# A change to a kernel

A Trainium2 kernel in raw Bass. Each change is traced through the code before it is run; then its result is given, and at the end why.

## The kernel

This version passes the check below.

~~~python
from contextlib import ExitStack
import numpy as np
import concourse.bass as bass
from concourse import mybir
F32 = mybir.dt.float32
F16 = mybir.dt.float16
I32 = mybir.dt.int32
ALU = mybir.AluOpType
ACT = mybir.ActivationFunctionType
AX_X = mybir.AxisListType.X
P = 128
BLOCK = 16
GRID_MAX = 6.0
SCALE_FLOOR = 1e-12
LN_EPS = 1e-5
EXPONENT = 0x7F800000
ROUND = 1.5 * 2.0 ** 22
TIES_DOWN = 1.0 - 2.0 ** -22
H_SHRINK = 2.0 ** -5
class Line:
    def __init__(self, sem):
        self.sem, self.count, self.queue = sem, 0, []
    def step(self, run, after=(), mark=True):
        self.count += mark
        self.queue.append((run, [m for m in after if m is not None], mark))
        return (self.sem, self.count) if mark else None
    def load(self, out, in_, sem, total, after=()):
        total[0] += 16
        self.queue.append((lambda e: e.dma_start(out, in_).then_inc(sem, 16), [m for m in after if m is not None], False))
        return (sem, total[0])
    def emit(self, engine):
        reached = {}
        for run, after, mark in self.queue:
            for sem, value in after:
                if reached.get(id(sem), 0) < value:
                    engine.wait_ge(sem, value)
                    reached[id(sem)] = value
            instruction = run(engine)
            if mark:
                instruction.then_inc(self.sem, 1)
def build(nc, x, ctx_kv, g_xattn, g_ffn, Wk, Wv, bv, Wq, bq, Wo, bo, w_gate, w_up, w_down, out):
    NBATCH, SEQ, D = x.shape
    KEYS = ctx_kv.shape[1]
    HID = w_gate.shape[0]
    KD, KH = D // P, HID // P
    TILES = SEQ // P
    NT = NBATCH * TILES
    ROWS = NBATCH * KEYS
    CT = -(-ROWS // P)
    HALF = ROWS // 2
    BANK = 512
    CHUNKS = [(c, min(BANK, HID - c)) for c in range(0, HID, BANK)]
    XBLK, HBLK = D // BLOCK, HID // BLOCK
    SLOTS = 4
    SOFT = float(D) ** -0.5
    assert D == BANK and HID % P == 0 and HALF <= BANK and 2 * HALF == ROWS
    ctx = ExitStack()
    with ctx:
        def sb(name, shape, dt=F32):
            return ctx.enter_context(nc.sbuf_tensor(name, shape, dt))
        def sem(name):
            return ctx.enter_context(nc.semaphore(name))
        wgu_hi = sb("wgu_hi", [P, KD, 2 * HID], F16)
        wgu_lo = sb("wgu_lo", [P, KD, 2 * HID], F16)
        wd = sb("wd", [P, 2 * KH * D], F16)
        wd_hi = wd[:, 0:KH * D].rearrange("p (k n) -> p k n", k=KH)
        wd_lo = wd[:, KH * D:2 * KH * D].rearrange("p (k n) -> p k n", k=KH)
        keyq = sb("keyq", [P, KD, ROWS])
        keyb = sb("keyb", [P, ROWS])
        valo = sb("valo", [P, NBATCH, D])
        ident = sb("ident", [P, P])
        neg_half = sb("neg_half", [P, TILES])
        scal = sb("scal", [P, 16])
        tanh_a, tanh_f = scal[:, 0:1], scal[:, 1:2]
        p_gu, inv_gu, h_fold, h_floor = (scal[:, i:i + 1] for i in (2, 3, 4, 5))
        p_d, inv_d, out_fold = (scal[:, i:i + 1] for i in (6, 7, 8))
        top_gu, top_d, all_gu, all_d = (scal[:, i:i + 1] for i in (9, 10, 11, 12))
        minus_round, plus_round = sb("minus_round", [P, 1]), sb("plus_round", [P, 1])
        neg_inv_gu = scal[:, 13:14]
        bias_rows = sb("bias_rows", [2 * KD, P])
        bias_cols = sb("bias_cols", [P, 2 * KD])
        bq_col, bv_col = bias_cols[:, 0:KD], bias_cols[:, KD:2 * KD]
        bqk_col = sb("bqk_col", [P, KD])
        ring = sb("ring", [P, SLOTS * TILES * D])
        SLOT = TILES * D
        def x_tile(t):
            s = (t // TILES) % SLOTS * SLOT + t % TILES * D
            return ring[:, s:s + D]
        def stage(i):
            return ring[:, i * SLOT:(i + 1) * SLOT].rearrange("p (r n) -> p r n", r=KD)
        stage_a, stage_b, w_T = stage(1), stage(2), stage(3)
        valo_raw = ring[:, 2 * SLOT:2 * SLOT + CT * D].rearrange("p (r n) -> p r n", r=CT)
        wd32 = wd[:, :].bitcast(F32)
        ctx_nat = wd32[:, 0:CT * D].rearrange("p (r n) -> p r n", r=CT)
        ctx_T = wd32[:, CT * D:CT * D + KD * ROWS].rearrange("p (k n) -> p k n", k=KD)
        vo = wd32[:, 0:KD * D].rearrange("p (k n) -> p k n", k=KD)
        arena = sb("arena", [P, 2 * KH * D])
        taken = [0]
        def cut(n):
            taken[0] += n
            assert taken[0] <= 2 * KH * D
            return arena[:, taken[0] - n:taken[0]]
        h_buf = [None, cut(HID)]
        h_q = cut(HID)
        hT = [[cut(HID // 2).bitcast(F16).rearrange("p (k n) -> p k n", k=KH) for _ in range(2)] for _ in range(2)]
        down_raw = arena[:, 0:taken[0]].rearrange("p (r n) -> p r n", r=KD)
        silu = [cut(BANK) for _ in range(2)]
        h_buf[0] = cut(HID)
        h_v, h_c = cut(HID), cut(HID)
        assert CT * D <= 2 * SLOT - HID
        h_early = {1: ring[:, 4 * SLOT - HID:4 * SLOT], 2: ring[:, 2 * SLOT:2 * SLOT + HID]}
        def h_of(t):
            return h_early[t] if t in h_early else h_buf[t % 2]
        xn1 = sb("xn1", [P, TILES, D])
        xnT = [sb(f"xnT{i}", [P, KD, P]) for i in range(2)]
        prob = sb("prob", [P, TILES, KEYS])
        probT = sb("probT", [KEYS, TILES * P])
        xwork = sb("xwork", [P, 3 * D])
        x_v, x_c, x_q = (xwork[:, i * D:(i + 1) * D] for i in range(3))
        xT = [[sb(f"xT{i}{part}", [P, KD, P], F16) for part in ("hi", "lo")] for i in range(2)]
        stats1 = sb("stats1", [P, TILES, 6])
        mv1 = sb("mv1", [P, TILES, 2])
        rstd1 = sb("rstd1", [P, TILES])
        stats2 = sb("stats2", [P, 6])
        mv2 = sb("mv2", [P, 2])
        rstd2 = sb("rstd2", [P, 1])
        neg_top = sb("neg_top", [P, TILES])
        den = sb("den", [P, TILES])
        rden = sb("rden", [P, TILES])
        x_s, x_r = sb("x_s", [P, XBLK]), sb("x_r", [P, XBLK])
        h_s, h_r = sb("h_s", [P, HBLK]), sb("h_r", [P, HBLK])
        NWB = 2 * KH * XBLK
        gu_s, gu_r = xwork[:, 0:NWB], xwork[:, NWB:2 * NWB]
        NDB = KD * HBLK
        d_s, d_r = sb("d_s", [P, NDB]), sb("d_r", [P, NDB])
        bo_rows = sb("bo_rows", [P, D])[:, :]
        bank = [ctx.enter_context(nc.psum_tensor(f"bank{i}", [P, BANK], F32)) for i in range(8)]
        gate_ps, up_ps = bank[0:2], bank[2:4]
        down_ps, att_ps = bank[4], bank[5]
        turn_ps = bank[6:8]
        pe, act, dve, pool, sp = (Line(sem(f"done_{n}")) for n in ("pe", "act", "dve", "pool", "sp"))
        loads = [0]
        def load(out_, in_, name, after=()):
            return sp.load(out_, in_, sem(name), [0], after)
        bank_free = {}
        def blocks(ap):
            return ap.rearrange("p (b k) -> p b k", k=BLOCK)
        def spread(ap):
            n = ap.shape[1]
            return ap.rearrange("p (b k) -> p b k", k=1).broadcast_to([P, n, BLOCK])
        turns, turn_banks = [0], (6, 7)
        weight_turns, weight_banks = [0], (2, 3, 4)
        def turn(sources, ready, count=turns, banks=turn_banks):
            b = banks[count[0] % len(banks)]
            count[0] += 1
            at = bank[b]
            n = sum(s.shape[0] for s in sources)
            col = 0
            for i, s in enumerate(sources):
                rows = s.shape[0]
                def run(e, s=s, rows=rows, col=col):
                    return e.transpose(at[0:s.shape[1], col:col + rows], s, ident[0:rows, 0:rows])
                done = pe.step(run, after=[ident_ready] + list(ready) + bank_free.get(b, []), mark=(i == len(sources) - 1))
                col += rows
            return b, at[:, 0:n], done
        def high_part(src, done, hi, free=(), factor=None):
            if factor is None:
                return act.step(lambda e: e.copy(hi, src), after=[done] + list(free))
            return act.step(lambda e: e.activation(hi, src, ACT.Copy, scale=factor), after=[done] + list(free))
        def low_part(b, src, high, hi, lo, free=(), factor=None):
            if factor is None:
                n = dve.step(lambda e: e.tensor_tensor(lo, src, hi, ALU.subtract), after=[high] + list(free))
            else:
                n = dve.step(lambda e: e.scalar_tensor_tensor(lo, src, factor, hi, ALU.mult, ALU.subtract), after=[high] + list(free))
            bank_free[b] = [high, n]
            return high, n
        def split(b, src, done, hi, lo, free=(), factor=None):
            return low_part(b, src, high_part(src, done, hi, free, factor), hi, lo, free, factor)
        def block_tops(src, s, after):
            return dve.step(lambda e: e.tensor_reduce(s, blocks(src), axis=AX_X, op=ALU.max, apply_absolute_value=True), after=after)
        def block_scales(s, r, floor, after):
            a = dve.step(lambda e: e.tensor_scalar(s, s, 1.0 / GRID_MAX, floor, ALU.mult, ALU.max), after=after)
            b = dve.step(lambda e: e.reciprocal(r, s), after=[a])
            return dve.step(lambda e: e.tensor_scalar(r, r, TIES_DOWN, None, ALU.mult), after=[b])
        def times_blocks(line, dst, src, s, after):
            return line.step(lambda e: e.tensor_tensor(blocks(dst), blocks(src), spread(s), ALU.mult), after=after)
        def rounding(v, c, after):
            a = dve.step(lambda e: e.tensor_scalar(c.bitcast(I32), v.bitcast(I32), EXPONENT, None, ALU.bitwise_and), after=after)
            return dve.step(lambda e: e.tensor_scalar(c, c, 1.0, ROUND, ALU.max, ALU.mult), after=[a])
        def exponents(v, c, after):
            a = dve.step(lambda e: e.tensor_scalar(c.bitcast(I32), v.bitcast(I32), EXPONENT, None, ALU.bitwise_and), after=after)
            return act.step(lambda e: e.activation(c, c, ACT.Relu, scale=ROUND, bias=minus_round[:, :]), after=[a, minus_ready])
        def round_negated(v, c, after):
            a = dve.step(lambda e: e.scalar_tensor_tensor(v, c, ROUND, v, ALU.add, ALU.add), after=after)
            return dve.step(lambda e: e.scalar_tensor_tensor(v, c, ROUND, v, ALU.add, ALU.subtract), after=[a])
        def round_to_grid(v, c, after, line=dve):
            a = line.step(lambda e: e.tensor_tensor(v, v, c, ALU.add), after=after)
            return line.step(lambda e: e.tensor_tensor(v, v, c, ALU.subtract), after=[a])
        a = pool.step(lambda e: e.memset(ident[:, :], 0.0))
        ident_ready = pool.step(lambda e: e.affine_select(
            out=ident[:, :], in_=ident[:, :], compare_op=ALU.not_equal, fill=1.0, base=0,
            pattern=[[-1, P]], channel_multiplier=1), after=[a])
        half_ready = pool.step(lambda e: e.memset(neg_half[:, :], -0.5))
        minus_ready = pool.step(lambda e: e.memset(minus_round[:, :], -ROUND))
        plus_ready = pool.step(lambda e: e.memset(plus_round[:, :], ROUND))
        ctx_rows = ctx_kv.rearrange("b s d -> (b s) d")
        whole = ROWS // P
        by_rows = lambda w: w.rearrange("(r p) d -> p r d", p=P)
        kq_loaded = [[load(at[:, r, :], w[r * P:(r + 1) * P, :], f"ld_{name}{r}") for at, w, name in ((stage_a, Wk, "wk"), (stage_b, Wq, "wq"))]
                     for r in range(KD)]
        small = [load(bias_rows[0:KD, :], bq.rearrange("(r p) -> r p", p=P), "ld_bq"),
                 load(bias_rows[KD:2 * KD, :], bv.rearrange("(r p) -> r p", p=P), "ld_bv")]
        xs_loaded = [None] * NBATCH
        x_sems = [sem(f"ld_x{i}") for i in range(SLOTS)]
        x_totals = [[0] for _ in range(SLOTS)]
        x_rows = x.rearrange("b (r p) d -> b p r d", p=P)
        out_rows = out.rearrange("b (r p) d -> b p r d", p=P)
        st_sems = [sem(f"st_x{i}") for i in range(SLOTS)]
        st_totals = [[0] for _ in range(SLOTS)]
        def load_x(b, after=()):
            s = b % SLOTS
            dst = ring[:, s * SLOT:(s + 1) * SLOT].rearrange("p (r d) -> p r d", r=TILES)
            xs_loaded[b] = sp.load(dst, x_rows[b], x_sems[s], x_totals[s], after)
        pairs = []
        for j in range(KH // 2):
            pairs += [[(0, 2 * j), (0, 2 * j + 1)], [(1, 2 * j), (1, 2 * j + 1)]]
        if KH % 2:
            pairs.append([(0, KH - 1), (1, KH - 1)])
        gu_src = (w_gate, w_up)
        gu_loaded = []
        for j, ((m0, r0), (m1, r1)) in enumerate(pairs):
            if j == 1:
                ctx_loaded = [
                    load(ctx_nat[:, 0:whole, :], ctx_rows[0:whole * P, :].rearrange("(r p) d -> p r d", p=P), "ld_ctx"),
                    load(ctx_nat[0:ROWS - whole * P, whole, :], ctx_rows[whole * P:ROWS, :], "ld_ctx_tail"),
                ]
            if j == 4:
                load_x(0)
                small += [load(bo_rows, bo.rearrange("(a d) -> a d", a=1).broadcast_to([P, D]), "ld_bo"),
                          load(tanh_a, g_xattn.rearrange("(a d) -> a d", a=1).broadcast_to([P, 1]), "ld_ga"),
                          load(tanh_f, g_ffn.rearrange("(a d) -> a d", a=1).broadcast_to([P, 1]), "ld_gf")]
            base = 2 * j * D
            if m0 == m1:
                gu_loaded.append([load(arena[:, base:base + 2 * D].rearrange("p (r d) -> p r d", r=2),
                                       by_rows(gu_src[m0])[:, r0:r0 + 2, :], f"ld_gu{j}")])
            else:
                gu_loaded.append([load(arena[:, base + i * D:base + (i + 1) * D],
                                       gu_src[m][r * P:(r + 1) * P, :], f"ld_gu{j}_{i}")
                                  for i, (m, r) in enumerate(pairs[j])])
        def copy_out(src, dst, after, b, scale=None, bias=None):
            if scale is None and bias is None:
                m = act.step(lambda e: e.copy(dst, src), after=after)
            elif bias is None:
                m = act.step(lambda e: e.mul(dst, src, scale), after=after)
            else:
                m = act.step(lambda e: e.activation(dst, src, ACT.Identity, bias=bias), after=after)
            bank_free[b] = [m]
            return m
        mm_banks = [0]
        def product(shape, pairs_, after, b=None):
            if b is None:
                b = mm_banks[0] % 2
                mm_banks[0] += 1
            at = bank[b][0:shape[0], 0:shape[1]]
            for i, (l, r) in enumerate(pairs_):
                done = pe.step(lambda e, l=l, r=r, i=i: e.matmul(at, l, r, start=(i == 0), stop=(i == len(pairs_) - 1)),
                               after=list(after) + bank_free.get(b, []), mark=(i == len(pairs_) - 1))
            return b, at, done
        def transposed(nat, ready, free):
            out_ = []
            for r in range(KD):
                b, at, done = turn([nat[:, r, k * P:(k + 1) * P] for k in range(KD)], ready)
                out_.append(copy_out(at.rearrange("p (k n) -> p k n", k=KD), w_T[:, :, r * P:(r + 1) * P], [done] + list(free), b))
            return out_
        QK_BANKS = (0, 1, 5, 4)
        def attention_setup():
            nonlocal key_ready
            qk, done = [], None
            for r in range(KD):
                for m in range(KD):
                    done = pe.step(lambda e, r=r, m=m: e.matmul(bank[QK_BANKS[m]][:, 0:D], stage_a[:, r, m * P:(m + 1) * P], stage_b[:, r, :], start=(r == 0), stop=(r == KD - 1)),
                                   after=kq_loaded[r], mark=(r == KD - 1))
                    if r == KD - 1:
                        qk.append(copy_out(bank[QK_BANKS[m]][:, 0:D], w_T[:, m, :], [done], QK_BANKS[m]))
                yield
            b, at, bias_turned = turn([bias_rows[:, :]], small[0:2])
            bias_ready = copy_out(at, bias_cols[:, :], [bias_turned], b)
            wo_loaded = load(stage_b, by_rows(Wo), "ld_wo", after=[done])
            b = mm_banks[0] % 2
            mm_banks[0] += 1
            for m in range(KD):
                for r in range(KD):
                    done = pe.step(lambda e, b=b, m=m, r=r: e.matmul(bank[b][:, m:m + 1], stage_a[:, r, m * P:(m + 1) * P], bq_col[:, r:r + 1], start=(r == 0), stop=(r == KD - 1)),
                                   after=[bias_ready] + bank_free.get(b, []), mark=(r == KD - 1))
            bqk = copy_out(bank[b][:, 0:KD], bqk_col[:, :], [done], b)
            wv_loaded = load(stage_a, by_rows(Wv), "ld_wv", after=[done])
            ctx_done = []
            for r in range(CT):
                rows = min(P, ROWS - r * P)
                b, at, done = turn([ctx_nat[0:rows, r, k * P:(k + 1) * P] for k in range(KD)], ctx_loaded)
                ctx_done.append(copy_out(at.rearrange("p (k n) -> p k n", k=KD), ctx_T[:, :, r * P:r * P + rows], [done], b))
            ctx_nat_read = done
            yield
            key = []
            for m in range(KD):
                for j in range(2):
                    b, at, done = product([P, HALF], [(w_T[:, k, m * P:(m + 1) * P], ctx_T[:, k, j * HALF:(j + 1) * HALF]) for k in range(KD)], qk + ctx_done)
                    key.append(copy_out(at, keyq[:, m, j * HALF:(j + 1) * HALF], [done], b, scale=SOFT))
                yield
            key_mm = done
            for j in range(2):
                b, at, done = product([P, HALF], [(bqk_col[:, k:k + 1].broadcast_to([P, P]), ctx_T[:, k, j * HALF:(j + 1) * HALF]) for k in range(KD)], [bqk])
                key.append(copy_out(at, keyb[:, j * HALF:(j + 1) * HALF], [done], b, scale=SOFT))
            key_ready = key
            yield
            wo_T = transposed(stage_b, [wo_loaded], [key_mm])
            wo_read = wo_T[-1]
            yield
            vo_done = []
            for m in range(KD):
                b, at, done = product([P, D], [(stage_a[:, r, m * P:(m + 1) * P], w_T[:, r, :]) for r in range(KD)], [wv_loaded] + wo_T)
                vo_done.append(copy_out(at, vo[:, m, :], [done, ctx_nat_read], b))
                yield
            load_x(1, [done])
            bo_s = dve.step(lambda e: e.tensor_scalar(bo_rows, bo_rows, tanh_a, None, ALU.mult), after=[tanhs[0], small[2]])
            b, at, done = product([P, D], [(bv_col[:, r:r + 1].broadcast_to([P, P]), w_T[:, r, :]) for r in range(KD)], [bias_ready])
            yield
            row = dve.step(lambda e, at=at: e.scalar_tensor_tensor(bo_rows, at, tanh_a, bo_rows, ALU.mult, ALU.add), after=[done, bo_s])
            bank_free[b] = [row]
            w_T_read = done
            n = 0
            for r in range(CT):
                rows = min(P, ROWS - r * P)
                b, at, done = product([rows, D], [(ctx_T[:, k, r * P:r * P + rows], vo[:, k, :]) for k in range(KD)], vo_done, 5 if r >= CT - 2 else None)
                yield
                m = dve.step(lambda e, r=r, at=at, rows=rows: e.scalar_tensor_tensor(valo_raw[0:rows, r, :], at, tanh_a[0:rows, :], bo_rows[0:rows, :], ALU.mult, ALU.add),
                             after=[done, row, w_T_read, wo_read])
                bank_free[b] = [m]
                while n < NBATCH and (n + 1) * KEYS <= r * P + rows:
                    if n < WIDE_FROM:
                        move_values(n, m)
                    else:
                        to_move.append((n, m))
                    n += 1
            setup_mm.append(done)
        def move_values(n, made):
            valo_ready[n], row = [], n * KEYS
            while row < (n + 1) * KEYS:
                q, o = divmod(row, P)
                k = min(P - o, (n + 1) * KEYS - row)
                d0 = row - n * KEYS
                valo_ready[n].append(load(valo[d0:d0 + k, n, :], valo_raw[o:o + k, q, :], f"mv_valo{n}_{q}",
                                          after=[made] + (list(wide_read.values()) if n >= WIDE_FROM else [])))
                row += k
        key_ready, valo_ready, to_move = None, {}, []
        WIDE_FROM = NBATCH - 4
        setup_mm = []
        att = {}
        def ln1_stats(b):
            st = [dve.step(lambda e, i=i: e.bn_stats(stats1[:, i, :], x_tile(b * TILES + i)), after=[xs_loaded[b]] + att.get("xn_read", [])) for i in range(TILES)]
            ag = [dve.step(lambda e, i=i: e.bn_aggr(mv1[:, i, :], stats1[:, i, :]), after=[st[i]]) for i in range(TILES)]
            a = pool.step(lambda e: e.tensor_scalar(mv1[:, :, 1], mv1[:, :, 1], LN_EPS, None, ALU.add), after=ag[-1:])
            att["rstd"] = pool.step(lambda e: e.tensor_tensor(rstd1[:, :], mv1[:, :, 1], neg_half[:, :], ALU.pow), after=[a, half_ready])
        def ln1_apply(b):
            r = att["rstd"]
            att["xn"] = [dve.step(lambda e, i=i: e.tensor_scalar(xn1[:, i, :], x_tile(b * TILES + i), mv1[:, i, 0:1], rstd1[:, i:i + 1], ALU.subtract, ALU.mult), after=[r] + att.get("xn_read", []) + [down_read.get(0)])
                         for i in range(TILES)]
            att["xn_read"] = []
            att["scores"] = []
        def att_turn(i):
            b, at, done = turn([xn1[:, i, k * P:(k + 1) * P] for k in range(KD)], [att["xn"][i]])
            att["xn_read"].append(done)
            free = att.get(("xnT_read", i % 2))
            att[("xnT", i % 2)] = copy_out(at.rearrange("p (k n) -> p k n", k=KD), xnT[i % 2][:, :, :], [done, free], b)
        def att_scores(b, i):
            for k in range(KD):
                done = pe.step(lambda e, k=k: e.matmul(att_ps[:, i * KEYS:(i + 1) * KEYS], xnT[i % 2][:, k, :], keyq[:, k, b * KEYS:(b + 1) * KEYS],
                                                       start=(k == 0), stop=(k == KD - 1)),
                               after=[att[("xnT", i % 2)]] + key_ready + bank_free.get(5, []), mark=(k == KD - 1))
            att[("xnT_read", i % 2)] = done
            att["scores"].append(done)
        def att_softmax(b):
            sc = att_ps[:, 0:TILES * KEYS].rearrange("p (i n) -> p i n", i=TILES)
            kb = keyb[:, b * KEYS:(b + 1) * KEYS].rearrange("p (a n) -> p a n", a=1).broadcast_to([P, TILES, KEYS])
            a = dve.step(lambda e: e.tensor_tensor(prob[:, :, :], sc, kb, ALU.add), after=att["scores"] + att.get("prob_read", []) + [att.get("rden")])
            bank_free[5] = [a]
            m = dve.step(lambda e: e.tensor_reduce(neg_top[:, :], prob[:, :, :], axis=AX_X, op=ALU.max, negate=True), after=[a])
            ex = [act.step(lambda e, i=i: e.activation(prob[:, i, :], prob[:, i, :], ACT.Exp, bias=neg_top[:, i:i + 1]), after=[m]) for i in range(TILES)]
            att["prob"] = ex
        def att_sums():
            s = dve.step(lambda e: e.tensor_reduce(den[:, :], prob[:, :, :], axis=AX_X, op=ALU.add), after=att["prob"])
            att["rden"] = dve.step(lambda e: e.reciprocal(rden[:, :], den[:, :]), after=[s] + att.get("x1", [])[-1:])
        def att_probT():
            for i in range(TILES):
                done = pe.step(lambda e, i=i: e.transpose(att_ps[0:KEYS, i * P:(i + 1) * P], prob[:, i, :], ident[:, :]),
                               after=att["prob"] + bank_free[5], mark=(i == TILES - 1))
            att["prob_read"] = [done]
            att["probT"] = copy_out(att_ps[0:KEYS, :], probT[:, :], [done] + att.get("probT_read", []), 5)
        def att_values(b, i, at=5):
            done = pe.step(lambda e: e.matmul(bank[at][:, 0:D], probT[:, i * P:(i + 1) * P], valo[0:KEYS, b, :], start=True, stop=True),
                           after=[att["probT"]] + valo_ready[b] + bank_free[at])
            att["probT_read"] = [done]
            xt = x_tile(b * TILES + i)
            m = dve.step(lambda e: e.scalar_tensor_tensor(xt, bank[at][:, 0:D], rden[:, i:i + 1], xt, ALU.mult, ALU.add), after=[done, att["rden"], att["xn"][i]])
            bank_free[at] = [m]
            if i == 0:
                att["x1"] = []
            att["x1"].append(m)
            x1_ready[b * TILES + i] = m
        x1_ready = {}
        def top_power(s, scaled, top, every, power, inv, after):
            a = dve.step(lambda e: e.tensor_reduce(top, s[:, 0:scaled], axis=AX_X, op=ALU.max), after=after)
            rest = dve.step(lambda e: e.tensor_reduce(every, s[:, scaled:], axis=AX_X, op=ALU.max), after=after)
            a = dve.step(lambda e: e.scalar_tensor_tensor(top, top, GRID_MAX, every, ALU.mult, ALU.max), after=[a, rest])
            m = pool.step(lambda e: e.partition_all_reduce(every, top, P, bass.bass_isa.ReduceOp.max), after=[a])
            a = dve.step(lambda e: e.tensor_scalar(power, every, 2.0 ** -30, None, ALU.max), after=[m])
            a = dve.step(lambda e: e.tensor_scalar(power.bitcast(I32), power.bitcast(I32), EXPONENT, None, ALU.bitwise_and), after=[a])
            return dve.step(lambda e: e.reciprocal(inv, power), after=[a])
        wide_read = {}
        gu_top, gu_q, gu_v, gu_split, gu_turned = {}, {}, {}, {}, {}
        def chunk(j):
            return arena[:, 2 * j * D:2 * (j + 1) * D], slice(2 * j * XBLK, 2 * (j + 1) * XBLK)
        def wide_c(j):
            i = WIDE_FROM + 2 * (j % 2)
            return valo[:, i:i + 2, :].rearrange("p a n -> p (a n)")
        def gu_tops(j):
            src, bl = chunk(j)
            gu_top[j] = block_tops(src, gu_s[:, bl], gu_loaded[j])
        def gu_power():
            a = top_power(gu_s, 2 * len(gu_v) * XBLK, top_gu, all_gu, p_gu, inv_gu, [gu_top[len(pairs) - 1]])
            dve.step(lambda e: e.tensor_scalar(neg_inv_gu, inv_gu, -1.0, None, ALU.mult), after=[a])
            dve.step(lambda e: e.tensor_scalar(h_fold, inv_gu, H_SHRINK, None, ALU.mult), after=[a])
            return dve.step(lambda e: e.tensor_scalar(h_floor, inv_gu, inv_gu, SCALE_FLOOR / H_SHRINK, ALU.mult, ALU.mult), after=[a])
        def gu_divide(j):
            src, bl = chunk(j)
            a = block_scales(gu_s[:, bl], gu_r[:, bl], SCALE_FLOOR, [gu_top[j]])
            gu_v[j] = times_blocks(pool, src, src, gu_r[:, bl], [a])
        def gu_exponents(j):
            src, bl = chunk(j)
            gu_v[j] = exponents(src, wide_c(j), [gu_v[j], wide_read.get(j % 2)])
        def gu_round(j):
            src, bl = chunk(j)
            gu_v[j] = wide_read[j % 2] = round_negated(src, wide_c(j), [gu_v[j]])
            gu_q[j] = times_blocks(pool, src, src, gu_s[:, bl], [gu_v[j]])
        def gu_turn(n):
            j, i = divmod(n, 2)
            src = arena[:, n * D:(n + 1) * D]
            b, at, gu_turned[j] = turn([src[:, k * P:(k + 1) * P] for k in range(KD)], [gu_q[j]], weight_turns, weight_banks)
            m, r = pairs[j][i]
            cols = slice(m * HID + r * P, m * HID + (r + 1) * P)
            at = at.rearrange("p (k n) -> p k n", k=KD)
            in_banks.append((b, at, high_part(at, gu_turned[j], wgu_hi[:, :, cols], [p_ready], neg_inv_gu), (m, r)))
        def gu_low():
            while in_banks:
                b, at, high, (m, r) = in_banks.pop(0)
                cols = slice(m * HID + r * P, m * HID + (r + 1) * P)
                gu_split[(m, r)] = low_part(b, at, high, wgu_hi[:, :, cols], wgu_lo[:, :, cols], [p_ready], neg_inv_gu)
        in_banks = []
        d_top, d_v, d_q, d_split, d_turned = {}, {}, {}, [], {}
        def down_load():
            for r in range(KD):
                last = ((r + 1) * HID - 1) // (2 * D)
                d_loaded[r] = load(down_raw[:, r, :], w_down[r * P:(r + 1) * P, :], f"ld_wd{r}", after=[gu_turned[last]])
        d_loaded = {}
        def down_tops(r):
            d_top[r] = block_tops(down_raw[:, r, :], d_s[:, r * HBLK:(r + 1) * HBLK], [d_loaded[r]])
        def down_power():
            a = top_power(d_s, len(d_v) * HBLK, top_d, all_d, p_d, inv_d, [d_top[KD - 1]])
            a = dve.step(lambda e: e.tensor_scalar(out_fold, p_gu, p_gu, 1.0 / H_SHRINK, ALU.mult, ALU.mult), after=[a])
            return dve.step(lambda e: e.tensor_scalar(out_fold, out_fold, p_d, tanh_f, ALU.mult, ALU.mult), after=[a, tanhs[1]])
        def down_c(r):
            return xn1[:, :, :].rearrange("p i n -> p (i n)")[:, 0:HID] if r == 0 else (h_c, h_v)[r % 2]
        def down_divide(r):
            bl = slice(r * HBLK, (r + 1) * HBLK)
            a = block_scales(d_s[:, bl], d_r[:, bl], SCALE_FLOOR, [d_top[r]])
            d_v[r] = times_blocks(pool, down_raw[:, r, :], down_raw[:, r, :], d_r[:, bl], [a])
        def down_exponents(r):
            c = down_c(r)
            free = att["xn_read"] if r == 0 else [down_read.get(r - 2), gu_turned[len(pairs) - 1]]
            a = exponents(down_raw[:, r, :], c, [d_v[r]] + free)
            d_v[r] = act.step(lambda e: e.activation(c, c, ACT.Identity, bias=plus_round[:, :]), after=[a, plus_ready])
        def down_round(r):
            src, c = down_raw[:, r, :], down_c(r)
            a = down_read[r] = round_to_grid(src, c, [d_v[r]], (dve, pool)[r % 2])
            d_q[r] = times_blocks(pool, src, src, d_s[:, r * HBLK:(r + 1) * HBLK], [a])
        down_read = {}
        down_turns, down_turn_banks = [0], (4, 6, 7)
        def groups():
            return [range(k, min(k + 4, KH)) for k in range(0, KH, 4)]
        def down_turn(r, g):
            ks = groups()[g]
            b, at, done = turn([down_raw[:, r, k * P:(k + 1) * P] for k in ks], [d_q[r]], down_turns, down_turn_banks)
            d_split.extend(split(b, at.rearrange("p (k n) -> p k n", k=len(ks)), done,
                                 wd_hi[:, ks[0]:ks[-1] + 1, r * P:(r + 1) * P], wd_lo[:, ks[0]:ks[-1] + 1, r * P:(r + 1) * P], setup_mm, factor=inv_d))
            d_turned[(r, g)] = done
        ff = {}
        def x_stats(t):
            a = dve.step(lambda e: e.bn_stats(stats2[:, :], x_tile(t)), after=[x1_ready[t]])
            a = dve.step(lambda e: e.bn_aggr(mv2[:, :], stats2[:, :]), after=[a])
            a = pool.step(lambda e: e.tensor_scalar(mv2[:, 1:2], mv2[:, 1:2], LN_EPS, None, ALU.add), after=[a])
            ff["rstd"] = pool.step(lambda e: e.tensor_tensor(rstd2[:, :], mv2[:, 1:2], neg_half[:, 0:1], ALU.pow), after=[a, half_ready])
        def x_scales(t):
            a = dve.step(lambda e: e.tensor_scalar(x_v, x_tile(t), mv2[:, 0:1], rstd2[:, 0:1], ALU.subtract, ALU.mult),
                         after=[ff["rstd"], ff.get("xq"), gu_q[len(pairs) - 1]])
            ff["x_r"] = block_scales(x_s[:, :], x_r[:, :], SCALE_FLOOR, [block_tops(x_v, x_s[:, :], [a])])
        def x_divide():
            a = times_blocks(dve, x_v, x_v, x_r[:, :], [ff["x_r"]])
            ff["x_c"] = rounding(x_v, x_c, [a])
        def x_round():
            a = round_to_grid(x_v, x_c, [ff["x_c"]])
            ff["xq"] = times_blocks(pool, x_q, x_v, x_s[:, :], [a, ff.get("xq_read")])
        def x_turn(t):
            b, at, done = turn([x_q[:, k * P:(k + 1) * P] for k in range(KD)], [ff["xq"]])
            ff["xq_read"] = done
            free = [ff.get(("gu_mm", t - 2))]
            ff[("xT", t)] = split(b, at.rearrange("p (k n) -> p k n", k=KD), done, xT[t % 2][0][:, :, :], xT[t % 2][1][:, :, :], free)
        def gate_up(t, c, m):
            c0, n = CHUNKS[c]
            par = (t * len(CHUNKS) + c) % 2
            hi, lo = xT[t % 2]
            b = 2 * m + par
            cols = slice(m * HID + c0, m * HID + c0 + n)
            weights = [mark for r in range(c0 // P, (c0 + n) // P) for mark in gu_split[(m, r)]]
            terms = []
            for k in range(KD):
                terms += [(hi[:, k, :], wgu_hi[:, k, cols]), (hi[:, k, :], wgu_lo[:, k, cols]), (lo[:, k, :], wgu_hi[:, k, cols])]
            for i, (l, r) in enumerate(terms):
                done = pe.step(lambda e, l=l, r=r, i=i: e.matmul(bank[b][:, 0:n], l, r, start=(i == 0), stop=(i == len(terms) - 1)),
                               after=list(ff[("xT", t)]) + weights + bank_free.get(b, []), mark=(i == len(terms) - 1))
            if m == 0:
                s = act.step(lambda e: e.activation(silu[par][:, 0:n], bank[b][:, 0:n], ACT.Silu, scale=p_gu), after=[done, ff.get(("silu_read", par)), p_ready])
                bank_free[b] = [s]
                ff["silu"] = s
            else:
                ff["up"] = done
            ff[("gu_mm", t)] = done
        def hidden(t, c):
            c0, n = CHUNKS[c]
            par = (t * len(CHUNKS) + c) % 2
            free = ff.get(("h_read", 1 if t in h_early else t - 2 if t > 4 else t - 4))
            d = dve.step(lambda e: e.scalar_tensor_tensor(h_of(t)[:, c0:c0 + n], silu[par][:, 0:n], h_fold, bank[2 + par][:, 0:n], ALU.mult, ALU.mult),
                         after=[ff["up"], ff["silu"], gu_turned[len(pairs) - 1], free] + (list(d_turned.values()) if t == 3 else []) + ([m for n in valo_ready for m in valo_ready[n]] if t == 2 else []))
            bank_free[2 + par] = [d]
            ff[("silu_read", par)] = d
            ff["h"] = d
        SPLIT = 4 * P * ((KH - 1) // 4)
        PARTS = [slice(0, SPLIT), slice(SPLIT, HID)]
        def part_blocks(i):
            return slice(PARTS[i].start // BLOCK, PARTS[i].stop // BLOCK)
        def h_scales(t, i):
            h, bl = h_of(t)[:, PARTS[i]], part_blocks(i)
            a = block_tops(h, h_s[:, bl], [ff["h"], ff.get(("hq", i))])
            ff[("h_r", i)] = block_scales(h_s[:, bl], h_r[:, bl], h_floor, [a])
            ff[("h_v", i)] = times_blocks(pool, h_v[:, PARTS[i]], h, h_r[:, bl], [ff[("h_r", i)], ff.get(("hq", i))] + list(down_read.values()))
            ff[("h_read", t)] = ff[("h_v", i)]
        def h_rounding(i):
            ff[("h_c", i)] = rounding(h_v[:, PARTS[i]], h_c[:, PARTS[i]], [ff[("h_v", i)]])
        def h_round(i):
            a = round_to_grid(h_v[:, PARTS[i]], h_c[:, PARTS[i]], [ff[("h_c", i)]])
            ff[("hq", i)] = times_blocks(pool, h_q[:, PARTS[i]], h_v[:, PARTS[i]], h_s[:, part_blocks(i)], [a, ff.get(("hq_read", i))] + list(d_turned.values()))
        def h_turn(t, g):
            ks = groups()[g]
            i = int(ks[0] * P >= SPLIT)
            b, at, done = turn([h_q[:, k * P:(k + 1) * P] for k in ks], [ff[("hq", i)]])
            free = [ff.get(("down_mm", t - 2))] + list(d_turned.values())
            ff[("hT", t, g)] = split(b, at.rearrange("p (k n) -> p k n", k=len(ks)), done,
                                     hT[t % 2][0][:, ks[0]:ks[-1] + 1, :], hT[t % 2][1][:, ks[0]:ks[-1] + 1, :], free)
            ff[("hq_read", i)] = done
        def down(t, g):
            hi, lo = hT[t % 2]
            for k in groups()[g]:
                for i, (l, r) in enumerate([(hi[:, k, :], wd_hi[:, k, :]), (hi[:, k, :], wd_lo[:, k, :]), (lo[:, k, :], wd_hi[:, k, :])]):
                    done = pe.step(lambda e, l=l, r=r, k=k, i=i: e.matmul(down_ps[:, :], l, r, start=(k == 0 and i == 0), stop=(k == KH - 1 and i == 2)),
                                   after=list(ff[("hT", t, g)]) + d_split + bank_free.get(4, []), mark=(k == KH - 1 and i == 2))
            ff[("down_mm", t)] = done
        def finish(t):
            xt = x_tile(t)
            m = dve.step(lambda e: e.scalar_tensor_tensor(xt, down_ps[:, :], out_fold, xt, ALU.mult, ALU.add), after=[ff[("down_mm", t)]])
            bank_free[4] = [m]
            b = t // TILES
            s = b % SLOTS
            stored[b] = sp.load(out_rows[b][:, t % TILES, :], xt, st_sems[s], st_totals[s], [m])
            if t % TILES == TILES - 1 and b + SLOTS < NBATCH:
                load_x(b + SLOTS, [stored[b]])
        stored = {}
        tanhs = []
        setup = attention_setup()
        def setup_steps(n):
            for _ in range(n):
                next(setup, None)
        def down_step(r):
            if r < KD:
                down_divide(r)
            if 0 <= r - 1 < KD:
                down_exponents(r - 1)
            if 0 <= r - 2 < KD:
                down_round(r - 2)
        NPAIR = len(pairs)
        p_ready, turned = None, 0
        PIECES = [2, 2, 1, 2, 2, 1, 2, 2, 2, 1, 1, 1, 1, 0]
        SCORES_AT, VALUES_AT = 6, 11
        for j, pieces in enumerate(PIECES):
            if j == 3:
                tanhs += [act.step(lambda e: e.activation(tanh_a, tanh_a, ACT.Tanh), after=[small[3]]),
                          act.step(lambda e: e.activation(tanh_f, tanh_f, ACT.Tanh), after=[small[4]])]
            gu_low()
            if j < NPAIR:
                for i in range(3 * j, min(3 * j + 3, NPAIR)):
                    gu_tops(i)
                if 3 * j < NPAIR <= 3 * j + 3:
                    p_ready = gu_power()
                gu_divide(j)
            if 0 <= j - 1 < NPAIR:
                gu_exponents(j - 1)
            if 0 <= j - 2 < NPAIR:
                gu_round(j - 2)
            if p_ready is not None:
                for _ in weight_banks:
                    if turned < 2 * min(j - 2, NPAIR):
                        gu_turn(turned)
                        turned += 1
            if turned >= 12 and not d_loaded:
                down_load()
            if j == 3:
                ln1_stats(0)
            if j == 4:
                ln1_apply(0)
            if 0 <= j - SCORES_AT < TILES:
                att_turn(j - SCORES_AT)
            if j == VALUES_AT:
                for i, at in enumerate((5, 6, 7, 5)):
                    att_values(0, i, at)
            if j == VALUES_AT + 1:
                x_stats(0)
                gu_low()
                x_scales(0)
                x_divide()
                x_round()
            setup_steps(pieces)
            if 0 <= j - SCORES_AT < TILES:
                att_scores(0, j - SCORES_AT)
            if j == SCORES_AT + TILES - 1:
                att_softmax(0)
            if 10 <= j:
                down_tops(j - 10)
            if j >= VALUES_AT + 1:
                down_step(j - VALUES_AT - 1)
            if j == SCORES_AT + TILES:
                att_sums()
                att_probT()
        gu_low()
        while turned < 2 * NPAIR:
            gu_turn(turned)
            turned += 1
            gu_low()
        x_turn(0)
        down_power()
        down_step(2)
        def attention_part(t, at):
            b, s = t // TILES + 1, t % TILES
            if b >= NBATCH:
                return
            step = (s, at)
            if step == (0, "d stats"):
                ln1_stats(b)
            elif step == (0, "d apply"):
                ln1_apply(b)
            elif step == (0, "a3"):
                att_turn(0)
            elif step == (0, "a4"):
                att_scores(b, 0)
                att_turn(1)
            elif step == (1, "a1"):
                att_scores(b, 1)
                att_turn(2)
            elif step == (1, "a2"):
                att_scores(b, 2)
                att_turn(3)
            elif step == (1, "a3"):
                att_scores(b, 3)
            elif step == (1, "d soft"):
                att_softmax(b)
            elif step == (2, "a1"):
                att_sums()
                att_probT()
            elif step == (2, "a2"):
                att_values(b, 0)
            elif step == (2, "a3"):
                att_values(b, 1)
            elif step == (2, "a4"):
                att_values(b, 2)
            elif step == (3, "a1"):
                att_values(b, 3)
        def down_turn_row(r):
            for g in range(len(groups())):
                down_turn(r, g)
        def early_slot(t):
            gate_up(t, 0, 0)
            x_stats(t + 1)
            attention_part(t, "d stats")
            attention_part(t, "a1")
            if t == 0:
                setup_steps(1)
            if t == 1:
                down_step(KD)
            gate_up(t, 0, 1)
            x_scales(t + 1)
            hidden(t, 0)
            if t == 0:
                setup_steps(2)
                for n, made in to_move:
                    move_values(n, made)
            attention_part(t, "d apply")
            attention_part(t, "a2")
            gate_up(t, 1, 0)
            x_divide()
            x_round()
            if t == 1:
                down_step(KD + 1)
            if t == 2:
                down_turn_row(3)
            gate_up(t, 1, 1)
            hidden(t, 1)
            if t == 1:
                down_turn_row(1)
            if t == 2:
                h_scales(0, 0)
                h_scales(0, 1)
            gate_up(t, 2, 0)
            if t > 0:
                x_turn(t + 1)
            gate_up(t, 2, 1)
            if t == 0:
                x_turn(t + 1)
            hidden(t, 2)
            if t == 0:
                down_turn_row(0)
                down_step(3)
            if t == 1:
                down_turn_row(2)
            attention_part(t, "a3")
            attention_part(t, "a4")
            attention_part(t, "d soft")
            if t == 2:
                h_rounding(0)
                h_round(0)
                h_rounding(1)
                h_round(1)
        def catch_up_slot(t):
            gate_up(t, 0, 0)
            x_stats(t + 1)
            h_scales(1, 0)
            attention_part(t, "a1")
            h_turn(0, 0)
            h_scales(1, 1)
            load_x(3, [ff[("h_read", 1)]])
            gate_up(t, 0, 1)
            x_scales(t + 1)
            hidden(t, 0)
            h_turn(0, 1)
            gate_up(t, 1, 0)
            x_divide()
            h_turn(0, 2)
            h_rounding(0)
            h_round(0)
            h_scales(2, 0)
            x_round()
            gate_up(t, 1, 1)
            hidden(t, 1)
            h_rounding(1)
            h_round(1)
            h_scales(2, 1)
            load_x(2, [ff[("h_read", 2)]])
            down(0, 0)
            h_turn(1, 0)
            gate_up(t, 2, 0)
            h_turn(1, 1)
            h_rounding(0)
            h_round(0)
            gate_up(t, 2, 1)
            hidden(t, 2)
            h_turn(1, 2)
            h_rounding(1)
            h_round(1)
            down(0, 1)
            x_turn(t + 1)
            down(0, 2)
            finish(0)
            h_scales(3, 0)
            h_turn(2, 0)
            down(1, 0)
            h_turn(2, 1)
            h_scales(3, 1)
            h_rounding(0)
            down(1, 1)
            h_turn(2, 2)
            h_round(0)
            down(1, 2)
        def full_slot(t):
            more = t + 1 < NT
            gate_up(t, 0, 0)
            finish(t - 3)
            h_rounding(1)
            h_round(1)
            if more:
                x_stats(t + 1)
            attention_part(t, "d stats")
            attention_part(t, "a1")
            gate_up(t, 0, 1)
            if more:
                x_scales(t + 1)
            hidden(t, 0)
            attention_part(t, "d apply")
            attention_part(t, "a2")
            gate_up(t, 1, 0)
            if more:
                x_divide()
            h_turn(t - 1, 0)
            if more:
                x_round()
            gate_up(t, 1, 1)
            hidden(t, 1)
            h_turn(t - 1, 1)
            h_scales(t, 0)
            gate_up(t, 2, 0)
            h_turn(t - 1, 2)
            gate_up(t, 2, 1)
            hidden(t, 2)
            attention_part(t, "a3")
            h_scales(t, 1)
            h_rounding(0)
            down(t - 2, 0)
            if more:
                x_turn(t + 1)
            h_round(0)
            down(t - 2, 1)
            attention_part(t, "a4")
            attention_part(t, "d soft")
            down(t - 2, 2)
        for t in range(NT):
            (early_slot if t < 3 else catch_up_slot if t == 3 else full_slot)(t)
        h_rounding(1)
        finish(NT - 3)
        h_round(1)
        down(NT - 2, 0)
        h_turn(NT - 1, 0)
        down(NT - 2, 1)
        h_turn(NT - 1, 1)
        down(NT - 2, 2)
        h_turn(NT - 1, 2)
        finish(NT - 2)
        for g in range(len(groups())):
            down(NT - 1, g)
        finish(NT - 1)
        block = ctx.enter_context(nc.Block())
        @block.sync
        def _(e):
            sp.emit(e)
            for s, total in zip(st_sems, st_totals):
                e.wait_ge(s, total[0])
        @block.scalar
        def _(e):
            act.emit(e)
        @block.vector
        def _(e):
            dve.emit(e)
        @block.gpsimd
        def _(e):
            pool.emit(e)
        @block.tensor
        def _(e):
            pe.emit(e)
_INS = ["x", "ctx_1024", "g_xattn", "g_ffn", "L0_xattn_Wk", "L0_xattn_Wv", "L0_xattn_bv", "L0_xattn_Wq", "L0_xattn_bq",
        "L0_xattn_Wo", "L0_xattn_bo", "L0_ffn_w_gate", "L0_ffn_w_up", "L0_ffn_w_down"]
def kernel(**inputs):
    import concourse.bacc as _bacc
    from concourse.bass_utils import run_bass_kernel_spmd as _run
    nc = _bacc.Bacc("TRN2", target_bir_lowering=False, num_devices=1)
    arrays, args = {}, []
    for name in _INS:
        a = np.ascontiguousarray(inputs[name])
        arrays[f"in_{name}_dram"] = a
        args.append(nc.dram_tensor(f"in_{name}_dram", a.shape, mybir.dt.from_np(a.dtype), kind="ExternalInput").ap())
    args.append(nc.dram_tensor("out_dram", inputs["x"].shape, F32, kind="ExternalOutput").ap())
    build(nc, *args)
    r = _run(nc, [arrays], core_ids=[0])
    return r.results[0]["out_dram"]
~~~

## The check

Each version is built for the chip and then run in the instruction-level simulator with its race detector on. The run must end, and the outputs must be finite and agree with the reference within bounds. A version can fail by a data race, a semaphore race, a deadlock, NaN or inf, wrong values, a read of memory that it has not written, or a refusal by the build. The simulator fills memory that was never written with NaN and refuses most reads of bytes that still belong to an earlier tile.

## Change 1, to the kernel above

~~~diff
--- before.py
+++ after.py
@@ -331,7 +331,7 @@
             n = 0
             for r in range(CT):
                 rows = min(P, ROWS - r * P)
-                b, at, done = product([rows, D], [(ctx_T[:, k, r * P:r * P + rows], vo[:, k, :]) for k in range(KD)], vo_done, 5 if r >= CT - 2 else None)
+                b, at, done = product([rows, D], [(ctx_T[:, k, r * P:r * P + rows], vo[:, k, :]) for k in range(KD)], vo_done, {CT - 2: 5, CT - 1: 4}.get(r))
                 yield
                 m = dve.step(lambda e, r=r, at=at, rows=rows: e.scalar_tensor_tensor(valo_raw[0:rows, r, :], at, tanh_a[0:rows, :], bo_rows[0:rows, :], ALU.mult, ALU.add),
                              after=[done, row, w_T_read, wo_read])
@@ -597,7 +597,7 @@
                 down_round(r - 2)
         NPAIR = len(pairs)
         p_ready, turned = None, 0
-        PIECES = [2, 2, 1, 2, 2, 1, 2, 2, 2, 1, 1, 1, 1, 0]
+        PIECES = [5, 1, 1, 1, 1, 1, 2, 2, 2, 1, 1, 1, 1, 0]
         SCORES_AT, VALUES_AT = 6, 11
         for j, pieces in enumerate(PIECES):
             if j == 3:
@@ -612,6 +612,8 @@
                 gu_divide(j)
             if 0 <= j - 1 < NPAIR:
                 gu_exponents(j - 1)
+            if j == SCORES_AT + TILES:
+                att_softmax(0)
             if 0 <= j - 2 < NPAIR:
                 gu_round(j - 2)
             if p_ready is not None:
@@ -636,11 +638,11 @@
                 x_scales(0)
                 x_divide()
                 x_round()
+            if j == VALUES_AT + 2:
+                x_turn(0)
             setup_steps(pieces)
             if 0 <= j - SCORES_AT < TILES:
                 att_scores(0, j - SCORES_AT)
-            if j == SCORES_AT + TILES - 1:
-                att_softmax(0)
             if 10 <= j:
                 down_tops(j - 10)
             if j >= VALUES_AT + 1:
@@ -648,14 +650,7 @@
             if j == SCORES_AT + TILES:
                 att_sums()
                 att_probT()
-        gu_low()
-        while turned < 2 * NPAIR:
-            gu_turn(turned)
-            turned += 1
-            gu_low()
-        x_turn(0)
-        down_power()
-        down_step(2)
+        assert turned == 2 * NPAIR
         def attention_part(t, at):
             b, s = t // TILES + 1, t % TILES
             if b >= NBATCH:
@@ -696,11 +691,14 @@
                 down_turn(r, g)
         def early_slot(t):
             gate_up(t, 0, 0)
+            if t == 0:
+                gu_low()
             x_stats(t + 1)
-            attention_part(t, "d stats")
             attention_part(t, "a1")
             if t == 0:
                 setup_steps(1)
+                down_power()
+            attention_part(t, "d stats")
             if t == 1:
                 down_step(KD)
             gate_up(t, 0, 1)
@@ -710,6 +708,7 @@
                 setup_steps(2)
                 for n, made in to_move:
                     move_values(n, made)
+                down_step(2)
             attention_part(t, "d apply")
             attention_part(t, "a2")
             gate_up(t, 1, 0)
~~~

### Trace

1. Hunks in order.
 - `product(...)` for the value rows: r = CT-2 stays in bank 5, r = CT-1 moves to bank 4.
 - `PIECES`: the first five entries change from 2,2,1,2,2 to 5,1,1,1,1.
 - `att_softmax(0)`: from the end of j=9 to j=10, between `gu_exponents(9)` and `gu_round(8)`; touches bank 5, `prob`, `neg_top`.
 - `x_turn(0)`: from after the loop to j=13, ahead of `setup_steps`; banks 6/7, `xT[0]`.
 - Tail removed: `gu_low`, the `while`, `down_power`, `down_step(2)`; an assert on `turned` is added.
 - `early_slot(0)`: gains `gu_low` after `gate_up(0,0,0)`, `down_power` after `setup_steps(1)`, `down_step(2)` after the moves. "d stats" now follows "a1".

2. Sizes. The shapes are not printed. Three chunks of 512 put KH between 9 and 12, and the mixed-pair branches suggest an odd KH; HID = 1408, KH = 11 fits the arena: cuts 1408+1408+2816+1024+4224 = 10880 of 11264. Then NPAIR = 10+1 = 11. The assert on CT gives CT at most 5; CT = 5 is taken.

3. Can the assert fire? `p_ready` is set where 3j < 11 <= 3j+3, so j=3. Turns run while `turned < 2 * min(j - 2, NPAIR)`: j=3 gives 2, j=8 gives 12, j=12 gives 20, j=13 gives 22. The value is 22 = 2*11, so the removed `while` never ran. With KH = 12 the limit would be 22 against 24 and the build would stop. The shape is not shown, so this leaves some risk.

4. Generator position. Yields: 4 (QK), 1 (ctx), 4 (key), 1 (keyb), 1 (wo), 4 (vo), 1 (bv), 5 (rows) = 21. Old sums: 2,4,5,7,9,10,12,14,16,17,18,19,20,20. New sums: 5,6,7,8,9,10,12,14,16,17,18,19,20,20. From j=4 both agree. Thus only segments 1 to 8 come earlier. `tanhs[0]` is used in segment 16 (j=8), after its creation at j=3. `key_ready` is set in segment 10 (j=5), before `att_scores` at j=6.

5. Does running segment 5 at j=0 stall anything in a circle? It waits for `kq_loaded`, `small[0:2]` and `ctx_loaded`, all queued on sync without waits before the loop. `ld_wo` and `ld_wv` follow them and wait for PE marks that depend only on those loads, on scalar copies and on pool's `ident_ready`. Scalar has nothing from the gate chain ahead of them. No cycle. Turn banks run 6 (bias), then 7,6,7,6,7, each with `bank_free` set by `copy_out`.

6. Softmax move. `att["scores"]` holds four marks by the end of j=9. Bank 5 users between the old and new place: none, since weight turns use 2,3,4. `att_sums` and `att_probT` at the end of j=10 still follow, and read `att["prob"]` and `bank_free[5]` after both are set. `keyb` was written before the scores started, through `key_ready`. The exponentials sit in scalar's queue after `gu_exponents(9)` and wait on an earlier vector reduce. Closed.

7. `x_turn(0)` at j=13. `ff["xq"]` comes from `x_round` at j=12. The `x_v` write there waits for `gu_q[len(pairs) - 1]`, that is `gu_q[10]`, made by `gu_round(10)` at j=12, so xwork's `gu_s`/`gu_r` are dead. Banks 6 and 7 were last used by `att_values` at j=11, whose marks are in `bank_free`. The split sets `bank_free` at once. `xT[0]` has no earlier user. `xq_read` now exists before `x_round` for tile 1, as it did before. No circle: PE waits pool, pool waits vector entries from j=12.

8. Is a weight bank reused before its low part is queued? At j=12 turns 18,19 use banks 2,3 and are emptied by the `gu_low` in the j=12 block. At j=13 turn 20 uses bank 4 and turn 21 bank 2; they remain in `in_banks`. Next PE work: `x_turn` (6/7), then `gate_up(0,0,0)`: b = 2*0+0 = 0, columns 0 to 511, needing `gu_split[(0,0..3)]`, all present. Bank 0 was last used by row product r=2 (allocation number 18 counted from 0), whose reader was queued in segment 20 at j=12. Then `gu_low` sets `bank_free[4]` and `bank_free[2]`. `gate_up(0,0,1)` uses bank 2 afterwards. `gu_split[(0,10)]` is read first in chunk 2, later still. The order holds.

9. Bank 4 for r=4. Segment 21 runs in `setup_steps(1)`, after `gu_low`; `bank_free[4]` then holds the high and low marks of turn 20, so the matmul waits for both. Its reader `m` is queued in segment 22 within `setup_steps(2)`, which sets `bank_free[4] = [m]`. Between the two, PE gets only `gate_up(0,0,1)` in bank 2. The first `down_turn` takes bank 4 later, with that mark. The Trainium skill's PSUM page makes a same-bank collision an error, yet each handover here is a semaphore wait. Bank 5 for r=3 (j=12) waits for the last `att_values` reader, and its own reader is in segment 21, before any batch-1 scores.

10. `down_power` placement. `len(d_v)` must match the blocks already divided: `down_divide(0)` ran at j=12 and `down_divide(1)` at j=13, so it is 2, and `down_divide(2)` comes with `down_step(2)`, still later. Blocks 2 and 3 are raw tops, as `d_s[:, scaled:]` assumes; `d_top[3]` is from j=13. The `d_s` write of block 1 was waited for by its reciprocal on the vector queue, so the new read is covered despite the relaxed same-engine rule in the Trainium skill's VectorE page.

11. Who orders scalar's read of `inv_d` in `down_turn`? It waits for PE, PE for `d_q[0]`, that for `down_round(0)` on vector. This now sits in `down_step(2)`, behind `down_power` in the FIFO, so the vector count covers it. `down_turn_row(0)` finds `d_q[0]` and `setup_mm` filled, as segment 22 has run.

12. `down_step(2)` against `xn1`: `down_c(0)` is `xn1`. `ln1_apply(1)` waits for `down_read.get(0)`; "d apply" is called after `down_step(2)`, so the entry exists rather than None. "d stats" writes only `stats1`, `mv1` and `rstd1`, not `xn1`, and "a1" does nothing at s=0, so swapping them changes no pair. `down_exponents(1)` writes `h_v` after `gu_turned[10]`, set at j=13. `down_step(3)` follows later in the same slot.

13. Circles in slot 0. Vector meets, in order, the low parts, `x_stats(1)`, m of r=3, `down_power`, "d stats", `x_scales`, `hidden(0,0)`, m of r=4, then `down_step(2)`. Of these, PE's r=4 product needs only the low parts, which come first; pool's all-reduce needs only vector work before it; `round(0)` needs scalar work from j=13. All edges point back.

14. Weighing. No fault was found. The riskiest new access is the r=CT-1 product into bank 4, closed by the `gu_low()` before `setup_steps(1)` and by `bank_free[4]`. What remains is the unseen shape behind the assert. The forecast is a pass.

Verdict before the run: it passes the check (chance of passing: 88 in 100).

### Result

The version passed the check.

## Why change 1 passed

A near version failed with a data race:

~~~text
PsumBankConflict: PSUM bank conflict (core 0): PE WRITE(bank4) and the earlier Activation READ(bank4) both use PSUM bank 4, partitions 0-31, and nothing orders them: the earlier instruction is Activation instruction #72 and engine PE is only synchronized with Activation instructions through #71.
Prior Instruction I-334 : ACT Activation wait:S[done_pe]>=71 out=[dt.float16@wgu_hi_set+1280:[[11264, 128], [2816, 4], [1, 128]]] in=[dt.float32@bank4_set:[[512, 128], [1, 512]], 0, dt.float32@scal_set+13:[[16, 128], [1, 1]], 0] func=ActivationFunctionType.Copy  update:S[done_act]++1
[cut]
~~~

From that version to this one:

~~~diff
--- before.py
+++ after.py
@@ -598,5 +598,5 @@
         NPAIR = len(pairs)
         p_ready, turned = None, 0
-        PIECES = [5, 1, 1, 1, 1, 1, 2, 2, 2, 1, 1, 1, 1, 1]
+        PIECES = [5, 1, 1, 1, 1, 1, 2, 2, 2, 1, 1, 1, 1, 0]
         SCORES_AT, VALUES_AT = 6, 11
         for j, pieces in enumerate(PIECES):
~~~

The easiest place to break is the last value-row product, which `{CT - 2: 5, CT - 1: 4}.get(r)` sends to bank 4. At j=13 `gu_turn(20)` also uses bank 4. Its `high_part` copy is queued on Activation, but `bank_free[4]` is only renewed in `low_part`, when `gu_low()` runs. `product` reads `bank_free.get(b, [])` when it is traced.

With the final `PIECES` entry 0, the entries sum to 20. The 21st segment then waits for `setup_steps(1)` in `early_slot(0)`, after `gu_low()`, so PE waits for both readers of turn 20.

With the entry 1 that segment ran at j=13, before `gu_low()`. `bank_free[4]` still held turn 17's marks. The message shows the unguarded reader: an Activation Copy from bank 4 into `wgu_hi_set+1280`, which is column block 10 of `w_gate`, turn 20. PE was synchronized only through #71 and the reader is #72. The PE write is cut from the message; it is likely the r = CT-1 product.

The deciding rule is the message's: two engines' uses of one bank and quadrant need an order. The PSUM page agrees, calling a same bank and quadrant collision a hardware error. The pass settles nothing about the chip.

The trace in hindsight. The forecast was right. Steps 8 and 9 decided it: turn 20 stays in `in_banks` at j=13, and `gu_low()` renews `bank_free[4]` before the bank 4 product is traced.

Step 4 is false in "only segments 1 to 8 come earlier". Segments 1 and 2 run at j=0 in both versions, so only 3 to 8 move.

The shape in step 2 was inferred. The message's row of 11264 is 4 times 2816, so HID is 1408 and KH is 11. That settles the doubt over `assert turned == 2 * NPAIR` in steps 3 and 14. CT = 5 in step 2 remains an inference, but the near version's failure fits it.

To carry over. When bank marks are recorded at trace time by a deferred call such as `gu_low()`, check that every product newly placed in that bank is traced after the call, and count the generator segments to find where it lands.
